# A change to a kernel

A Trainium2 kernel in raw Bass. Each change is traced through the code before it is run; then its result is given, and at the end why.

## The inputs

From the reference program:

~~~python
kernel_name = 'mk_seq_postln_d1_jaxref_r2_db3043'
_drawn_inputs = setup_inputs
def setup_inputs(seed: int=0):
    np.random.seed(seed)
    _w = jnp.asarray
    def _L0_attn_setup():
        import jax, jax.numpy as jnp
        import numpy as np
        import math
        D_MODEL = 512
        NHEAD = 16
        M = 128
        D_K = D_MODEL // NHEAD
        EPS = 1e-06
        def create_orf(key, d_k, m):
            k1, k2 = jax.random.split(key)
            n_blocks = math.ceil(m / d_k)
            blocks = jax.random.normal(k1, (n_blocks, d_k, d_k), dtype=jnp.float32)
            q, _ = jnp.linalg.qr(blocks)
            scale = jnp.linalg.norm(jax.random.normal(k2, (m, d_k), dtype=jnp.float32), axis=1)
            return scale[:, None] * q.reshape(-1, d_k)[:m]
        def feature_map(x, orf):
            m, d_k = orf.shape
            proj = x @ orf.T / d_k ** 0.25
            norm = jnp.sum(x * x, axis=-1, keepdims=True) / (2.0 * math.sqrt(d_k))
            return (jnp.exp(proj - norm) + EPS) / math.sqrt(m)
        key = jax.random.key(seed)
        ks = jax.random.split(key, 10)
        s = 1.0 / math.sqrt(D_MODEL)
        inp = {'x': jax.random.normal(ks[0], (4, 2048, D_MODEL), dtype=jnp.float32)}
        names = ['q', 'k', 'v', 'o']
        for i, n in enumerate(names):
            inp[f'W{n}'] = jax.random.uniform(ks[1 + 2 * i], (D_MODEL, D_MODEL), dtype=jnp.float32, minval=-s, maxval=s)
            inp[f'b{n}'] = jax.random.uniform(ks[2 + 2 * i], (D_MODEL,), dtype=jnp.float32, minval=-s, maxval=s)
        inp['orf'] = create_orf(ks[9], D_K, M)
        return inp
    _L0_attn_in = _L0_attn_setup()
    def _L0_ffn_setup():
        import jax, jax.numpy as jnp
        import numpy as np
        EPS = 1e-05
        @jax.custom_vjp
        def ste_quantize(w):
            scale = jnp.maximum(jnp.mean(jnp.abs(w)), EPS)
            return jnp.clip(jnp.round(w / scale), -1.0, 1.0)
        def _ste_fwd(w):
            return (ste_quantize(w), None)
        def _ste_bwd(_, g):
            return (g,)
        ste_quantize.defvjp(_ste_fwd, _ste_bwd)
        key = jax.random.key(seed)
        k1, k2 = jax.random.split(key)
        x = jax.random.normal(k1, (8, 4096, 512), dtype=jnp.float32)
        weight = jax.random.normal(k2, (512, 512), dtype=jnp.float32) * 0.02
        return {'x': x, 'weight': weight}
    _L0_ffn_in = _L0_ffn_setup()
    _d = {'L0_attn_x': _L0_attn_in['x'], 'L0_attn_Wq': _L0_attn_in['Wq'], 'L0_attn_bq': _L0_attn_in['bq'], 'L0_attn_Wk': _L0_attn_in['Wk'], 'L0_attn_bk': _L0_attn_in['bk'], 'L0_attn_Wv': _L0_attn_in['Wv'], 'L0_attn_bv': _L0_attn_in['bv'], 'L0_attn_Wo': _L0_attn_in['Wo'], 'L0_attn_bo': _L0_attn_in['bo'], 'L0_attn_orf': _L0_attn_in['orf'], 'L0_ffn_weight': _L0_ffn_in['weight']}
    _x0 = _d['L0_attn_x']
    _d['L0_attn_x'] = jax.random.normal(jax.random.fold_in(jax.random.key(seed), 1), (8, 1024, 512), dtype=_x0.dtype)
    del _x0
    return _d
def setup_inputs(seed=0):
    import zlib
    import numpy as np
    out = dict(_drawn_inputs(seed))
    spreads = {}
    factors = {}
    for name, (base, spread) in spreads.items():
        noise = np.random.default_rng([zlib.crc32(name.encode()), seed]).standard_normal(out[name].shape)
        drawn = base * np.exp(spread * noise) if base else spread * noise
        out[name] = jnp.asarray(drawn.astype(out[name].dtype))
    for name, factor in factors.items():
        out[name] = (out[name] * factor).astype(out[name].dtype)
    return out
~~~

## The kernel

This version passes the check below. Parts that the changes do not touch are left out, as marked.

~~~python
import math
from contextlib import ExitStack
import concourse.bass as bass
from concourse import mybir
F32, F32R = mybir.dt.float32, mybir.dt.float32r
ACT, ALU = mybir.ActivationFunctionType, mybir.AluOpType
B, L, D, H, DH, M = 8, 1024, 512, 16, 32, 128
P = 128
KT = D // P
TT = L // P
HG = 4
NG = H // HG
NU = 2 * NG
HALF = L // 2
EPS, LN_EPS, W_EPS = 1e-6, 1e-5, 1e-5
C_EXP = DH ** -0.25
A_SQ = math.sqrt(1.0 / (2.0 * math.sqrt(DH)) / C_EXP)
QK = 3 * DH + 1
WARM = 24
KK = 2 * DH + 2
def is_key(u):
    return u % 2 == 0
def unit_stages(b, u):
    g = u // 2
    def later(k):
        n = NU * b + u + k
        return (n // NU, n % NU) if n < NU * B else None
    def project(unit, h, part):
        return [("P", *unit, h, part)] if unit else []
    def take(kind, unit, h):
        return [(kind, *unit, h)] if unit else []
    def f(*tiles):
        return [("F", b, u, n) for n in tiles]
    def xt(*tiles):
        return [("XT", b + 1, t) for t in tiles] if b + 1 < B else []
    two, three = later(2), later(3)
    p = [project(two, 0, 1), project(two, 1, 0), project(two, 1, 1), project(three, 0, 0)]
    s0, s1, l0, l1, q0, q1 = (take(kind, two, h) for kind in "SLQ" for h in range(2))
    norm = [("N", *two)] if two else []
    lift = [("LIFT", *two), ("NL", *two)] if two else []
    if is_key(u):
        st = [[("ST", b - 1, t)] if u == 0 and b else [] for t in (TT - 2, TT - 1)]
        half = [("G", b, g, r) for r in range(4)]
        if u == 0:
            seq = f(0, 1) + p[1] + s0 + l0 + f(2, 3) + q0 + st[0] + p[2] + f(4, 5) + half + s1 + l1 + f(6, 7) + q1 + norm + lift
            seq += st[1] + p[3]
        else:
            seq = f(0, 1) + p[0] + f(2, 3) + p[1] + s0 + l0 + f(4, 5) + q0 + half + p[2] + f(6, 7) + s1 + l1 + q1 + norm + lift + p[3]
        if u == 0 and b == 0:
            seq += [("WA", 0, k) for k in range(KT)]
        if u == 2 and b == 0:
            seq += [("WF", 0, 1)]
        if u == 2 and 0 < b < B - 1:
            seq += [("LX", b + 1, t) for t in range(4)]
        return seq
    kv = [("G", b, g, r) for r in range(4, 8)]
    if u < NU - 1:
        seq = p[0] + f(0, 1)
        if u == 1 and b == 0:
            seq += [("WS", 0)]
        if b + 1 == B and u == NU - 3:
            seq += p[1] + s0 + l0 + kv + f(2, 3) + p[2] + f(4, 5) + s1 + q0 + [("KVT", b, g)] + f(6, 7) + l1 + [("GG", b, g, 0)] + q1 + norm + lift
            seq += [("GG", b, g, 1), ("R", b, g, 0)] + [("LR", b, t) for t in range(4)]
        elif u < NU - 3:
            seq += kv + f(2, 3) + p[1] + [("KVT", b, g)] + s0 + l0 + f(4, 5) + p[2] + f(6, 7) + s1 + q0 + [("GG", b, g, 0)]
            seq += l1 + p[3] + [("R", b, g, 0), ("GG", b, g, 1)] + q1 + norm + lift
        else:
            seq += xt(0) + kv + f(2, 3) + p[1] + [("KVT", b, g)] + s0 + l0 + xt(1, 2) + f(4, 5) + xt(3)
            seq += [("LX", b + 1, t) for t in range(4, TT) if b + 1 < B] + p[2] + [("GG", b, g, 0), ("R", b, g, 0)] + q0
            seq += s1 + xt(4) + f(6, 7) + xt(5) + l1 + p[3] + xt(6, 7) + [("GG", b, g, 1)] + q1 + norm + lift
            seq += [("LR", b, t) for t in range(4)]
        seq += [("R", b, g, 1)] if b + 1 < B or u < NU - 3 else []
        if u == 1 and b == 0:
            seq += [("WF", 0, 0)]
        if u == 3 and b == 0:
            seq.insert(seq.index(("L", 0, 5, 0)) + 1, ("WF", 0, 2))
            seq += [("WF", 0, 3)] + [("LX", 1, t) for t in range(4)]
        return seq
    if b + 1 == B:
        seq = [("AG", b, k, 0) for k in range(3)] + f(0, 1, 2) + kv + f(3) + [("KVT", b, g)] + f(4, 5) + [("A", b, 0), ("A", b, 1)]
        seq += [("OK", b, 0, k) for k in range(3)] + [("R", b, g - 1, 1), ("GG", b, g, 0), ("R", b, g, 0, 0), ("AG", b, g, 0, 0)] + f(6, 7)
        seq += [("OK", b, 1, k) for k in range(3)]
        seq += [("R", b, g, 0, 1), ("AG", b, g, 0, 1), ("OK", b, 0, 3), ("LN", b, 0), ("OK", b, 1, 3), ("LN", b, 1), ("A", b, 2), ("A", b, 3)]
        seq += [("GG", b, g, 1)] + [("OK", b, 2, k) for k in range(KT)] + [("LN", b, 2), ("Y", b, 0), ("A", b, 4)]
        return seq + [("LR", b, t) for t in range(4, TT)]
    v0 = [("V", b + 1, 0)] if two else []
    seq = p[0] + f(0, 1) + kv + f(2, 3) + p[1] + [("KVT", b, g)] + s0 + l0 + f(4, 5) + [("GG", b, g, 0)] + q0 + [("R", b, g, 0, 0)]
    seq += p[2] + f(6, 7) + s1 + l1 + [("A", b, 0), ("A", b, 1)] + v0 + [("R", b, g, 0, 1), ("GG", b, g, 1)]
    return seq + [("LR", b, t) for t in range(4, TT)]
def last_output_stages(b):
    def o(t, *chunks):
        return [("OK", b, t, k) for k in chunks or range(KT)]
    g = NG - 1
    seq = o(3) + [("AG", b, k, 1) for k in range(3)] + [("R", b, g, 1, 0), ("AG", b, g, 1, 0), ("YT", b, 0), ("LN", b, 3), ("Y", b, 1)]
    seq += [("A", b, 5)] + o(4, 0, 1, 2) + [("YT", b, 1), ("FF", b, 0), ("R", b, g, 1, 1), ("AG", b, g, 1, 1), ("Y", b, 2)]
    seq += [("A", b, 6), ("A", b, 7)]
    for t in range(4, TT):
        seq += o(t, 3) + [("LN", b, t)] + (o(t + 1, 0, 1, 2) if t + 1 < TT else []) + [("YT", b, t - 2), ("ST", b, t - 4), ("Y", b, t - 1), ("FF", b, t - 3)]
    seq += [("YT", b, TT - 2), ("ST", b, TT - 4), ("Y", b, TT - 1), ("FF", b, TT - 3), ("YT", b, TT - 1), ("FF", b, TT - 2)]
    return seq + [("ST", b, TT - 3), ("FF", b, TT - 1), ("ST", b, TT - 2), ("ST", b, TT - 1)]
def output_stages(b):
    more = b + 1 < B
    if not more:
        return last_output_stages(b)
    def v(t):
        return [("V", b + 1, t)]
    seq = [("O", b, 0), ("LN", b, 0), ("A", b, 2), ("R", b, NG - 1, 1, 0), ("O", b, 1), ("LN", b, 1), ("Y", b, 0), ("A", b, 3)]
    seq += [("O", b, 2), ("YT", b, 0), ("LN", b, 2), ("Y", b, 1)] + v(1) + [("FF", b, 0), ("YT", b, 1)]
    for t in range(3, TT):
        seq += ([("A", b, t + 1)] if t + 1 < TT else []) + [("O", b, t), ("LN", b, t), ("Y", b, t - 1), ("ST", b, t - 3)]
        seq += [("FF", b, t - 2)] + v(t - 1) + [("YT", b, t - 1)]
        if t == 3:
            seq += [("R", b, NG - 1, 1, 1)]
        if t == 4:
            seq += [("Q", b + 1, 1, 1), ("N", b + 1, 1)]
    seq += [("Y", b, TT - 1)] + v(TT - 1) + [("FF", b, TT - 2), ("ST", b, TT - 3), ("YT", b, TT - 1)]
    return seq + [("P", b + 1, 2, 0, 0), ("P", b + 1, 2, 0, 1), ("LIFT", b + 1, 1), ("FF", b, TT - 1), ("NL", b + 1, 1)]
def projected(u, h):
    return [("P", 0, u, h, 0), ("P", 0, u, h, 1), ("S", 0, u, h), ("L", 0, u, h), ("Q", 0, u, h)]
def first(kind, *tiles):
    return [(kind, 0, t) for t in tiles]
PROLOGUE = [("W", 0, 0, 0), ("W", 0, 0, 1)] + first("XT", 0) + [("W", 0, 0, 2), ("W", 0, 0, 3)] + first("LW", 1)
PROLOGUE += first("XT", 1, 2, 3) + first("V", 0) + first("W", 1) + first("LW", 2)
PROLOGUE += first("XT", 4) + first("V", 1) + first("XT", 5, 6, 7) + first("V", 2) + [("C", 0, 0), ("C", 0, 1)] + first("V", 3)
PROLOGUE += projected(0, 0)[:4] + [("W", 0, 2, 0), ("W", 0, 2, 1)] + projected(0, 1)[:4] + [("W", 0, 2, 2), ("W", 0, 2, 3)]
PROLOGUE += first("V", 4) + [("Q", 0, 0, 0), ("Q", 0, 0, 1), ("N", 0, 0), ("LIFT", 0, 0), ("NL", 0, 0)]
PROLOGUE += projected(1, 0) + first("V", 5) + projected(1, 1) + [("N", 0, 1), ("LIFT", 0, 1), ("NL", 0, 1)] + first("V", 6)
PROLOGUE += [("BO", 0)] + first("W", 3) + first("V", 7) + first("LW", 3) + [("P", 0, 2, 0, 0), ("P", 0, 2, 0, 1)]
SCHEDULE = list(PROLOGUE)
for _b in range(B):
    for _u in range(NU):
        SCHEDULE += unit_stages(_b, _u)
    SCHEDULE += output_stages(_b)
RING = {"V": (0, 1), "P": (0, 1), "O": (0, 1), "FF": (0, 1), "F": (2, 3, 4), "YT": (2, 3, 4)}
def ring(stage):
    if stage[0] == "OK":
        return (0, 1) if stage[2] < 2 else (0, 1, 2, 3, 4)
    if stage[0] in ("YT", "FF") and stage[1] + 1 == B:
        return (0, 1, 2, 3, 4)
    return RING.get(stage[0])
def bank_uses(seq):
    at = {stage: n for n, stage in enumerate(seq)}
    last = [(-1, None)] * 5
    held, out = {}, []
    for n, stage in enumerate(seq):
        if stage[0] in ("S", "L"):
            out.append((held[("P", *stage[1:], 0)], None))
        elif stage[0] == "LN":
            out.append((held.get(("O", *stage[1:]), held.get(("OK", *stage[1:], 0))), None))
        elif stage[0] == "P" and stage[4]:
            out.append((held[(*stage[:4], 0)], None))
        elif stage[0] == "OK" and stage[3]:
            out.append((held[(*stage[:3], 0)], None))
        elif ring(stage) is None:
            out.append((None, None))
        else:
            bank = min(ring(stage), key=lambda k: last[k][0])
# ... lines 158 to 162 left out
def attention_kernel(nc, x, xt, wq, wk, wv, wo, wff, bias, bo, orf, out):
    x_tiles = x.rearrange("b (t p) d -> b t p d", p=P)
    xt_tiles = xt.rearrange("b t p (k c) -> b t p k c", k=KT)
    out_tiles = out.rearrange("b (t p) d -> b t p d", p=P)
    ctx = ExitStack()
    with ctx:
        def sb(name, shape, dt=F32):
            return ctx.enter_context(nc.sbuf_tensor(name, shape, dt))
        def sem(name):
            return ctx.enter_context(nc.semaphore(name))
        WH = {w: sb(f"W{w}_hi", [P, KT, D], F32R) for w in "qkvo"}
        WL = {w: sb(f"W{w}_lo", [P, KT, D], F32R) for w in "qkvo"}
        WT3 = sb("W_ternary", [P, KT, D], F32R)
        XH, XL = sb("x_hi", [P, KT, L], F32R), sb("x_lo", [P, KT, L], F32R)
        VA = sb("values_then_attention", [P, TT, D])
        ST = sb("stacks", [P, 2, 4 * L], F32R)
        EH, EL = sb("unit_hi", [P, 2, L], F32R), sb("unit_lo", [P, 2, L], F32R)
        SQ = sb("squares", [P, L])
        FE = sb("features", [P, 8, HG, M + 1])
        XR = sb("rows", [P, 4, D])
        BO = sb("out_bias", [P, D])
        ident = sb("ident", [P, P])
        WQS = sb("orf_query", [P, HG, M], F32R)
        MA = sb("orf_key_a", [P, 2 * M], F32R)
        MB = sb("orf_key_b", [P, 2, 2 * M], F32R)
        ones = sb("ones", [P, P])
        KVS = sb("kv_ksum", [P, 2, 2 * P])
        KVT = sb("kv_ksum_t", [P, 2 * P])
        TQ, NT = sb("squares_turned", [P, HALF]), sb("norms_turned", [P, DH])
        NN = sb("norm_rows", [P, 2, 2, DH], F32R)
        DR = sb("den", [P, 2, HALF])
        DT = sb("dens_turned", [P, 16 * (DH + 2)])
        cols = sb("cols", [P, 128])
        def col(a, n=1):
            return cols[:, a:a + n]
        BC, ABC, BVC = col(0, NU), col(NU, NU), col(2 * NU, KT)
        EPSL, EXPO, EV = col(21), col(22), col(23)
        NSUM = col(96, DH)
        SC, HS, NHS = col(25), col(26), col(27)
        RSUM, CC, WSUM = col(28, 2 * NG), col(36, 2 * NG), col(44, KT)
        turned = DT[:, :].rearrange("p (a c) -> p a c", c=DH + 2)
        by_token = [col(64 + 16 * h, 16) for h in range(2)]
        stats = sb("stats", [P, 2, 4, 12])
        def ln(kind, t, a, n=1):
            return stats[:, kind, t % 4, a:a + n]
        PS = [ctx.enter_context(nc.psum_tensor(f"ps{i}", [P, 512], F32)) for i in range(8)]
        ND, DN = PS[5:7], PS[7]
        class Signal:
            def __init__(self, name, per, credit=0, step=1):
                self.sem, self.per, self.credit, self.step = sem(name), per, credit, step
            def nth(self, batch, k):
                return (self.credit + k + batch * self.per) * self.step
        t_v, t_p = Signal("v_done", TT), Signal("p_done", 2 * NU)
        t_kvt = Signal("kvt_done", NG, 1)
        t_f, t_g, t_gg = Signal("f_done", 8 * NU, 9), Signal("g_done", 8 * NG), Signal("gg_done", 2 * NG, 1)
        t_o, t_yt, t_ff = Signal("o_done", TT), Signal("yt_done", TT), Signal("ff_done", TT, 1)
        a_xhi, a_v, a_p = Signal("x_hi_ready", TT), Signal("v_ready", TT), Signal("unit_hi_sq_ready", 4 * NU)
        a_exp, a_kc = Signal("features_ready", 8 * NU), Signal("kv_copied", 3 * NG)
        a_c = Signal("eps_sums_ready", 2 * NG)
        a_ahi = Signal("a_hi_ready", TT)
        a_y, a_yhi, a_out = Signal("y_ready", TT), Signal("y_hi_ready", TT), Signal("out_ready", TT)
        v_xlo, v_plo, v_n = Signal("x_lo_ready", 4, 4), Signal("unit_lo_ready", 2 * NU), Signal("norms_ready", 3 * NU, 2)
        v_sq, v_ns = Signal("squares_read", 2 * NU, 2), Signal("squares_summed", 2 * NU, 2)
        v_ks = Signal("features_added", 7 * NG)
        v_kvc = Signal("kv_ready", NG)
        v_dt, v_dr = Signal("den_turned", 2 * NG, 1), Signal("den_steps", 2 * 2 * NG)
        v_rc, v_a = Signal("reciprocal_ready", 2 * NG, 0, 2), Signal("attention_ready", 2 * NG, 2, 2)
        v_alo, v_ylo = Signal("a_lo_ready", TT, TT), Signal("y_lo_ready", TT, 2)
        v_ln = [Signal("ln1_steps", 3 * TT, 1), Signal("ln2_steps", 3 * TT, 4)]
# ... lines 232 to 239 left out
        def x_split(b, t):
            if b == 0:
                return v_xlo.sem, t + 1
            return (v_xlo.sem, v_xlo.nth(b, t + 1)) if t < 4 else (g_xlo.sem, g_xlo.nth(b - 1, t - 3))
        KEY_LIFTS, QUERY_LIFTS = 10, 12
        lifted = [Signal("keys_lifted", NG * KEY_LIFTS, 1, 16), Signal("queries_lifted", NG * QUERY_LIFTS, 1, 16)]
        n_lifted = [Signal("norms_lifted_even", HG * NG, 0, 16), Signal("norms_lifted_odd", HG * NG, 0, 16)]
        def unit_lifted(eng, b, u):
            sig, count = lifted[u % 2], (KEY_LIFTS if is_key(u) else QUERY_LIFTS) * (u // 2 + 1)
            eng.wait_ge(sig.sem, sig.nth(b, count))
        def norms_lifted(eng, b, u):
            sig = n_lifted[u % 2]
            if b or u >= 0:
                eng.wait_ge(sig.sem, sig.nth(b, HG * (u // 2 + 1)))
        s_ld, s_k, s_act, s_pool = (sem(n) for n in ("setup_loaded", "setup_consts", "setup_w_hi", "setup_ones"))
        s_wlo, s_chain, s_cols, s_orf = (sem(n) for n in ("setup_w_lo", "setup_chain", "setup_columns", "setup_orf"))
        s_bvo, s_bo, s_abs, s_sum, s_scale, s_tern = (sem(n) for n in (
            "setup_bias_product", "setup_bias", "setup_w_abs", "setup_w_sum", "setup_w_scale", "setup_ternary"))
# ... lines 258 to 267 left out
        def x_stage(b, t):
            flat = XR[:, t % 4, :] if b else VA[:, t, :]
            return flat.rearrange("p (k c) -> p k c", k=KT)
        def normed(b, t):
            return XR[:, t % 4, :] if b + 1 < B else VA[:, t, :]
        last_hi, last_lo = (X[:, :, :].rearrange("p k (s d) -> p (k s) d", d=D) for X in (XH, XL))
        def group_tokens(g, at):
            t0, n = (4 * at[0], 4) if len(at) == 1 else (4 * at[0] + 2 * at[1], 2)
            return slice(t0, t0 + n), slice(P * g, P * (g + 1))
        def turned_rows(b, t):
            if b + 1 < B:
                return ST[:, 1, 2048:2560], ST[:, 1, 2560:3072]
            return last_hi[:, t, :], last_lo[:, t, :]
        def x_rows(t):
            return XR[:, t, :].rearrange("p (a m) -> p a m", a=HG) if t < 4 else FE[:, t - 4, :, 0:M]
# ... lines 283 to 295 left out
        BANKING = bank_uses(SCHEDULE)
        def steps():
            for stage, (bank, old) in zip(SCHEDULE, BANKING):
                ps = None if bank is None else PS[bank]
                yield stage[0], stage[1], stage[2:], ps, old
        block = ctx.enter_context(nc.Block())
        @block.sync
        def _(sp):
            def by_chunk(w):
                return w.rearrange("p (k o) -> p k o", k=KT)
            def load_x(b, t):
                sp.dma_start(x_stage(b, t), xt_tiles[b, t]).then_inc(d_xl[t].sem, 16)
# ... lines 308 to 319 left out
            def wait(semaphore, value):
                sp.wait_ge(semaphore, value)
                sp.sem_inc(s_pin, 1)
            def load_rows(b, t):
                sp.dma_start(x_rows(t), x_tiles[b, t].rearrange("p (a m) -> p a m", a=HG)).then_inc(d_xr[t].sem, 16)
            for kind, b, at, _, _ in steps():
                if kind == "LW":
                    n = at[0]
                    if n < 3:
                        wait(s_wlo, 4 * n)
                    else:
                        wait(s_wlo, 16)
                        wait(s_bvo, 1)
                    dst, src = ((raw["q"], wq), (raw["o"], wo), (raw_ff, wff))[n - 1]
# ... lines 334 to 343 left out
                elif kind == "LR":
                    t = at[0]
                    if t >= 4:
                        wait(t_gg.sem, t_gg.nth(b, 2 * NG))
                    elif b + 1 < B:
                        wait(*x_split(b + 1, t + 4))
# ... lines 350 to 386 left out
        def _(pool):
            filled = [1]
            def fill_where(t, base, pattern, cm, fill):
                pool.wait_ge(s_k, filled[0])
                filled[0] += 1
                nc.gpsimd.affine_select(out=t, in_=t, compare_op=ALU.not_equal, fill=fill, base=base,
                                        pattern=pattern, channel_multiplier=cm).then_inc(s_k, 1)
# ... lines 394 to 405 left out
            nc.gpsimd.memset(masks[3 * DH:QK], -1.0).then_inc(s_k, 1)
            pool.wait_ge(s_wlo, 12)
            nc.gpsimd.memset(FE[:, :, :, M:M + 1], 1.0).then_inc(s_pool, 1)
            def layer_scale(k, b, t):
                sig, n = g_ln[k], 3 * t
                pool.wait_ge(v_ln[k].sem, v_ln[k].nth(b, 3 * t + 3))
                nc.gpsimd.tensor_scalar(ln(k, t, 8), ln(k, t, 7), LN_EPS, None, ALU.add).then_inc(sig.sem, 1)
                pool.wait_ge(sig.sem, sig.nth(b, n + 1))
                nc.gpsimd.tensor_tensor(ln(k, t, 10), ln(k, t, 8), EXPO, ALU.pow).then_inc(sig.sem, 1)
                pool.wait_ge(sig.sem, sig.nth(b, n + 2))
                nc.gpsimd.tensor_scalar(ln(k, t, 11), ln(k, t, 6), ln(k, t, 10), -1.0, ALU.mult, ALU.mult).then_inc(sig.sem, 1)
            def wait(semaphore, value):
                pool.wait_ge(semaphore, value)
                pool.sem_inc(s_pin, 1)
            def lift_norms(b, u):
                slot = ST[:, u % 2, :].bitcast(F32)
                wait(t_f.sem, t_f.nth(b, 8 * (u - 1)))
                if u == 1:
                    wait(t_ff.sem, t_ff.nth(b, 0))
                wait(v_n.sem, v_n.nth(b, 3 * u + 3))
                for h in range(HG):
                    for part in range(1):
                        row, c = (2 * DH + 2 * part + h % 2, L * (2 + h // 2)) if is_key(u) else (3 * DH + part, L * h)
                        pool.dma_start(slot[row:row + 1, c:c + L].rearrange("o (t c) -> o t c", c=DH),
                                       NN[DH * h:DH * (h + 1), u % 2, part, :].bitcast(F32)).then_inc(n_lifted[u % 2].sem, 16)
            for kind, b, at, _, _ in steps():
                t = at[0] if at else 0
                if kind == "NL":
                    lift_norms(b, t)
                elif kind == "XT" and b and t >= 4:
                    c = slice(P * t, P * (t + 1))
                    pool.wait_ge(a_xhi.sem, a_xhi.nth(b, t + 1))
                    nc.gpsimd.tensor_tensor(XL[:, :, c], x_stage(b, t), XH[:, :, c].bitcast(F32),
                                            ALU.subtract).then_inc(g_xlo.sem, 1)
                elif kind == "A":
                    pool.wait_ge(d_xr[t].sem, d_xr[t].nth(b, 1))
                    if b + 1 == B and t < 2:
                        pool.wait_ge(v_kvc.sem, v_kvc.nth(b, NG))
                    elif b + 1 == B and t < 4:
                        pool.wait_ge(v_glo.sem, v_glo.nth(0, 5))
# ... lines 446 to 453 left out
        def _(act):
            for sig in d_st:
                act.sem_inc(sig.sem, sig.credit * sig.step)
            act.dma_start(BC, bias[:, 0:NU]).then_inc(s_ld, 16)
            act.dma_start(BVC, bias[:, NU:NU + KT]).then_inc(s_ld, 16)
            act.dma_start(orf_t, orf).then_inc(s_ld, 16)
            def split_hi(b, t):
                act.wait_ge(v_a.sem, v_a.nth(b, 6 + t // 4) + t % 4 // 2 + 1)
                if t < 2:
                    act.wait_ge(t_f.sem, t_f.nth(b, 8 * NU))
                else:
                    act.wait_ge(t_o.sem, t_o.nth(b, t - 1))
                nc.scalar.activation(ST[:, 1, D * (t % 2):D * (t % 2 + 1)], VA[:, t, :], ACT.Copy).then_inc(a_ahi.sem, 1)
            def apply_norm(k, b, t):
                act.wait_ge(g_ln[k].sem, g_ln[k].nth(b, 3 * t + 3))
                row = normed(b, t)
                nc.scalar.activation(row, row, ACT.Identity, scale=ln(k, t, 10), bias=ln(k, t, 11))\
                    .then_inc((a_y, a_out)[k].sem, 1)
            for kind, b, at, ps, _ in steps():
                u = at[0] if at else 0
                if kind == "W":
                    if u:
                        act.wait_ge(s_w[u - 1], 16)
                    for k in at[1:] or range(KT):
                        if u == 0:
                            act.wait_ge(s_wv[k], 16)
                        w = "vkqo"[u]
                        nc.scalar.activation(WH[w][:, k, :], raw[w][:, k, :], ACT.Copy).then_inc(s_act, 1)
                elif kind == "WA":
                    act.wait_ge(s_w[3], 16)
                    nc.scalar.activation(WT3[:, u, :], raw_ff[:, u, :], ACT.Abs, accum_out=WSUM[:, u:u + 1]).then_inc(s_abs, 1)
                elif kind == "XT":
                    act.wait_ge(d_xl[u].sem, d_xl[u].nth(b, 1))
                    if b:
                        act.wait_ge(t_p.sem, t_p.nth(b - 1, 2 * NU - 1 + u // 4))
                    nc.scalar.activation(XH[:, :, P * u:P * (u + 1)], x_stage(b, u), ACT.Copy).then_inc(a_xhi.sem, 1)
                elif kind == "V":
                    act.wait_ge(t_v.sem, t_v.nth(b, u + 1))
                    act.wait_ge(v_alo.sem, v_alo.nth(b, u + 1 - TT))
                    nc.scalar.activation(VA[:, u, :], ps[:, :], ACT.Copy).then_inc(a_v.sem, 1)
                elif kind == "S":
                    h, half = at[1], slice(HALF * at[1], HALF * (at[1] + 1))
                    if b == 0 and u == 0 and h == 0:
                        act.wait_ge(s_cols, 1)
                    act.wait_ge(t_p.sem, t_p.nth(b, 2 * u + h + 1))
                    if h == 0:
                        unit_lifted(act, b, u - 2)
                    nc.scalar.activation(EH[:, u % 2, half], ps[:, :], ACT.Identity, bias=BC[:, u:u + 1]).then_inc(a_p.sem, 1)
                    act.wait_ge(v_sq.sem, v_sq.nth(b, 2 * (u - 1) + h + 1))
                    nc.scalar.activation(SQ[:, half], ps[:, :], ACT.Square, bias=ABC[:, u:u + 1],
                                         scale=A_SQ).then_inc(a_p.sem, 1)
                elif kind == "F":
# ... lines 506 to 531 left out
                elif kind == "KVT":
                    act.wait_ge(a_kc.sem, a_kc.nth(b, 3 * u + 3))
                    act.wait_ge(v_dr.sem, v_dr.nth(b, 4 * u))
                    nc.scalar.activation(turned[:, :, DH], RSUM[:, 2 * u + 1:2 * u + 2].broadcast_to([P, 16]), ACT.Copy,
                                         scale=EPS).then_inc(a_c.sem, 1)
                    nc.scalar.activation(CC[:, 2 * u:2 * u + 1], RSUM[:, 2 * u:2 * u + 1], ACT.Copy, scale=EPS).then_inc(a_c.sem, 1)
                elif kind == "A" and b + 1 < B:
                    split_hi(b, u)
                elif kind == "AG":
                    tiles, c = group_tokens(u, at[1:])
                    if len(at) == 2:
                        act.wait_ge(v_a.sem, v_a.nth(b, 2 * u + at[1] + 1))
                        act.wait_ge(t_p.sem, t_p.nth(b, 2 * NU))
                    else:
                        act.wait_ge(v_a.sem, v_a.nth(b, 2 * u + at[1]) + at[2] + 1)
# ... lines 547 to 559 left out
        def _(dve):
# ... lines 561 to 563 left out
            def link(ins):
                chain[0] += 1
                ins.then_inc(s_chain, 1)
                dve.wait_ge(s_chain, chain[0])
            def constant_columns():
                dve.wait_ge(s_k, 5)
                dve.wait_ge(s_ld, 16 * 3)
                nc.vector.tensor_scalar(ABC, BC, A_SQ, None, ALU.mult)
                for k in range(KT):
                    last = nc.vector.tensor_scalar(bv_rep[:, P * k:P * (k + 1)], ones[:, :], BVC[:, k:k + 1], None, ALU.mult)
                last.then_inc(s_cols, 1)
# ... lines 575 to 593 left out
            def weight_scale():
                dve.wait_ge(s_sum, 1)
                link(nc.vector.reduce_sum(SC, ND[1][:, 0:KT], axis=mybir.AxisListType.X))
                link(nc.vector.tensor_scalar(SC, SC, 1.0 / (D * D), W_EPS, ALU.mult, ALU.max))
                link(nc.vector.tensor_scalar(HS, SC, 0.5, None, ALU.mult))
                nc.vector.tensor_scalar(NHS, SC, -0.5, None, ALU.mult).then_inc(s_scale, 1)
            def ternary(k):
                dve.wait_ge(s_scale, 1)
                link(nc.vector.tensor_scalar(WT3[:, k, :], raw_ff[:, k, :], NHS, None, ALU.is_lt))
                nc.vector.scalar_tensor_tensor(out=WT3[:, k, :], in0=raw_ff[:, k, :], scalar=HS, in1=WT3[:, k, :].bitcast(F32),
                                               op0=ALU.is_gt, op1=ALU.subtract).then_inc(s_tern, 1)
            def layer_stats(k, b, t, source):
                sig, row, n = v_ln[k], normed(b, t), 3 * t
                source().then_inc(sig.sem, 1)
                dve.wait_ge(sig.sem, sig.nth(b, n + 1))
                nc.vector.bn_stats(ln(k, t, 0, 6), row).then_inc(sig.sem, 1)
                dve.wait_ge(sig.sem, sig.nth(b, n + 2))
                dve.sem_inc(s_pin, 1)
                nc.vector.bn_aggr(ln(k, t, 6, 2), ln(k, t, 0, 6)).then_inc(sig.sem, 1)
            def add_features(b, g, r):
                if r == 0:
                    return
                dve.wait_ge(a_exp.sem, a_exp.nth(b, 16 * g + r + 1))
                total = DR[:, 0, :].rearrange("p (a m) -> p a m", a=HG)
                if r == 1:
                    dve.wait_ge(v_a.sem, v_a.nth(b, max(2 * g - 1, 0)))
                    ins = nc.vector.tensor_tensor(total, FE[:, 0, :, 0:M], FE[:, 1, :, 0:M], ALU.add)
                else:
                    dve.wait_ge(v_ks.sem, v_ks.nth(b, 7 * g + r - 1))
                    ins = nc.vector.tensor_tensor(total, total, FE[:, r, :, 0:M], ALU.add)
                ins.then_inc(v_ks.sem, 1)
            def split_lo(b, t):
                dve.wait_ge(a_ahi.sem, a_ahi.nth(b, t + 1))
                nc.vector.tensor_tensor(ST[:, 1, 1024 + D * (t % 2):1024 + D * (t % 2 + 1)], VA[:, t, :],
                                        ST[:, 1, D * (t % 2):D * (t % 2 + 1)].bitcast(F32), ALU.subtract).then_inc(v_alo.sem, 1)
            for kind, b, at, ps, _ in steps():
                u = at[0] if at else 0
                if kind == "W":
                    for k in at[1:] or range(KT):
                        w = "vkqo"[u]
                        dve.wait_ge(s_act, 4 * u + k + 1)
                        nc.vector.tensor_tensor(WL[w][:, k, :], raw[w][:, k, :], WH[w][:, k, :].bitcast(F32),
                                                ALU.subtract).then_inc(s_wlo, 1)
                elif kind == "C":
                    (constant_columns, constant_rows)[u]()
# ... lines 639 to 644 left out
                elif kind == "WF":
                    ternary(u)
                elif kind == "XT" and (b == 0 or u < 4):
                    dve.wait_ge(a_xhi.sem, a_xhi.nth(b, u + 1))
                    c = slice(P * u, P * (u + 1))
                    nc.vector.tensor_tensor(XL[:, :, c], x_stage(b, u), XH[:, :, c].bitcast(F32),
                                            ALU.subtract).then_inc(v_xlo.sem, 1)
                elif kind == "L":
                    h, half = at[1], slice(HALF * at[1], HALF * (at[1] + 1))
                    dve.wait_ge(a_p.sem, a_p.nth(b, 2 * (2 * u + h) + 2))
                    if h == 0:
                        unit_lifted(dve, b, u - 2)
                    nc.vector.scalar_tensor_tensor(out=EL[:, u % 2, half], in0=ps[:, :], scalar=BC[:, u:u + 1],
                                                   in1=EH[:, u % 2, half].bitcast(F32), op0=ALU.add,
                                                   op1=ALU.subtract).then_inc(v_plo.sem, 1)
                elif kind == "Q":
                    h, half = at[1], slice(HALF * at[1], HALF * (at[1] + 1))
                    n = 2 * u + h
                    dve.wait_ge(a_p.sem, a_p.nth(b, 2 * n + 2))
                    dve.wait_ge(v_ns.sem, v_ns.nth(b, n))
                    nc.vector.transpose(TQ[:, :], SQ[:, half]).then_inc(v_sq.sem, 1)
                    dve.wait_ge(v_sq.sem, v_sq.nth(b, n + 1))
                    if h == 0:
# ... lines 668 to 683 left out
                elif kind == "F" and is_key(u):
                    add_features(b, u // 2, at[1])
                elif kind == "GG":
                    g, h = u, at[1]
                    n, den = 2 * (2 * g + h), by_token[h]
                    dve.wait_ge(t_gg.sem, t_gg.nth(b, 2 * g + h + 1))
                    dve.wait_ge(v_a.sem, v_a.nth(b, 2 * g + h - 1))
                    nc.vector.transpose(turned[:, :, 0:DH], DN[:, :].rearrange("p (a c) -> p a c", c=DH)).then_inc(v_dt.sem, 1)
                    dve.wait_ge(v_dt.sem, v_dt.nth(b, 2 * g + h + 1))
                    dve.wait_ge(a_c.sem, a_c.nth(b, 2 * g + 2))
                    nc.vector.reduce_sum(den, turned[:, :, DH - 1:DH + 1], axis=mybir.AxisListType.X).then_inc(v_dr.sem, 1)
                    dve.wait_ge(v_dr.sem, v_dr.nth(b, n + 1))
                    nc.vector.reciprocal(den, den).then_inc(v_dr.sem, 1)
                elif kind == "R":
                    g, h = u, at[1]
                    dve.wait_ge(v_dr.sem, v_dr.nth(b, 2 * (2 * g + h) + 2))
                    parts = [at[2]] if len(at) > 2 else [0, 1]
                    t0, t1 = 2 * parts[0], 2 * parts[-1] + 2
                    den = DR[:, h, P * t0:P * t1]
                    n = HG * (t1 - t0)
                    of_tokens = by_token[h][:, HG * t0:HG * t1].unsqueeze(2).broadcast_to([P, n, DH])
                    nc.vector.transpose(den.rearrange("p (a c) -> p a c", c=DH), of_tokens).then_inc(v_rc.sem, len(parts))
                    dve.wait_ge(v_rc.sem, v_rc.nth(b, 2 * g + h) + parts[-1] + 1)
                    nc.vector.scalar_tensor_tensor(
                        out=VA[:, 4 * h + t0:4 * h + t1, P * g:P * (g + 1)],
                        in0=ND[h][:, P * t0:P * t1].rearrange("p (t c) -> p t c", c=P),
                        scalar=CC[:, 2 * g:2 * g + 1], in1=den.rearrange("p (t c) -> p t c", c=P),
                        op0=ALU.add, op1=ALU.mult).then_inc(v_a.sem, len(parts))
                elif kind == "A" and b + 1 < B:
                    split_lo(b, u)
                elif kind == "AG":
                    tiles, c = group_tokens(u, at[1:])
                    dve.wait_ge(a_ghi.sem, a_ghi.nth(0, groups.index(at) + 1))
                    nc.vector.tensor_tensor(last_lo[:, tiles, c], VA[:, tiles, c], last_hi[:, tiles, c].bitcast(F32),
                                            ALU.subtract).then_inc(v_glo.sem, 1)
                elif kind == "LN":
                    dve.wait_ge(t_o.sem, t_o.nth(b, u + 1))
                    dve.wait_ge(g_xb.sem, g_xb.nth(b, u + 1))
                    if u >= 4 and b + 1 < B:
                        dve.wait_ge(d_st[u % 4].sem, d_st[u % 4].nth(b, 1))
                    elif u >= 4:
                        dve.wait_ge(a_y.sem, a_y.nth(b, u - 3))
                    layer_stats(0, b, u, lambda: nc.vector.tensor_tensor(
                        normed(b, u).rearrange("p (a m) -> p a m", a=HG), ps[:, :].rearrange("p (a m) -> p a m", a=HG),
                        x_rows(u), ALU.add))
                elif kind == "YT":
                    dve.wait_ge(a_yhi.sem, a_yhi.nth(b, u + 1))
                    hi, lo = turned_rows(b, u)
                    nc.vector.tensor_tensor(lo, ps[:, :], hi.bitcast(F32), ALU.subtract).then_inc(v_ylo.sem, 1)
                elif kind == "FF":
                    dve.wait_ge(t_ff.sem, t_ff.nth(b, u + 1))
                    if u >= 4 and b + 1 == B:
                        dve.wait_ge(a_out.sem, a_out.nth(b, u - 3))
                    row = normed(b, u)
                    layer_stats(1, b, u, lambda: nc.vector.scalar_tensor_tensor(
                        out=row, in0=ps[:, :], scalar=SC, in1=row, op0=ALU.mult, op1=ALU.add))
        @block.tensor
        def _(pe):
            for sig in (t_kvt, t_f, t_gg, t_ff):
                pe.sem_inc(sig.sem, sig.credit)
            mm = nc.tensor.matmul
            pe.wait_ge(s_ones, 1)
            for _ in range(WARM):
                mm(DN[:, 0:P], ones[:, :], ones[:, :], start=True, stop=True)
            def products(out, terms):
                for n, (a, b) in enumerate(terms):
                    last = mm(out, a, b, start=(n == 0), stop=(n == len(terms) - 1))
                return last
            for kind, b, at, ps, old in steps():
                u = at[0] if at else 0
                if old is not None:
                    sig, value = old_bank(old)
                    pe.wait_ge(sig.sem, value)
                if kind == "BO":
                    pe.wait_ge(s_cols, 1)
                    pe.wait_ge(s_w[2], 16)
                    for k in range(KT):
                        last = mm(DN[:, :], bv_rep[:, P * k:P * (k + 1)], raw["o"][:, k, :], start=(k == 0), stop=(k == KT - 1))
                    last.then_inc(s_bvo, 1)
                elif kind == "WS":
                    pe.wait_ge(s_abs, KT)
                    mm(ND[1][:, 0:KT], ones[:, :], WSUM, start=True, stop=True).then_inc(s_sum, 1)
                elif kind == "V":
                    c = slice(P * u, P * (u + 1))
                    pe.wait_ge(*x_split(b, u))
                    for k in range(KT):
                        if b == 0 and u == 0:
                            pe.wait_ge(s_wlo, k + 1)
                        mm(ps[:, :], XH[:, k, c], WH["v"][:, k, :], start=(k == 0), stop=False)
                        mm(ps[:, :], XH[:, k, c], WL["v"][:, k, :], start=False, stop=False)
                        last = mm(ps[:, :], XL[:, k, c], WH["v"][:, k, :], start=False, stop=(k == KT - 1))
                    last.then_inc(t_v.sem, 1)
                elif kind == "P":
                    w, g, h, part = "kq"[u % 2], u // 2, at[1], at[2]
                    o, c = slice(P * g, P * (g + 1)), slice(HALF * h, HALF * (h + 1))
                    if u == 0 and part == 0:
                        pe.wait_ge(a_xhi.sem, a_xhi.nth(b, 4 * h + 4))
                    elif u == 0:
                        pe.wait_ge(*x_split(b, 4 * h + 3))
                    if b == 0 and u < 2 and h == 0:
                        pe.wait_ge(s_wlo, 7 + 4 * u + part)
                    terms = [t for k in range(KT) for t in ((WH[w][:, k, o], XH[:, k, c]), (WL[w][:, k, o], XH[:, k, c]))]
                    terms += [(WH[w][:, k, o], XL[:, k, c]) for k in range(KT)]
                    for n in range(6 * part, 6 * part + 6):
                        last = mm(ps[:, :], *terms[n], start=(n == 0), stop=(n == len(terms) - 1))
                    if part:
                        last.then_inc(t_p.sem, 1)
                elif kind == "F":
                    r = at[1]
                    if r == 0:
                        if b == 0 and u == 0:
                            pe.wait_ge(s_orf, 1)
                        unit_lifted(pe, b, u)
                        norms_lifted(pe, b, u)
                    slot = ST[:, u % 2, :]
                    if is_key(u):
                        for p in range(2):
                            at_a, at_b = L * p + P * r, L * (2 + p) + P * r
                            last = products(ps[:, 256 * p:256 * (p + 1)], [(slot[:, at_a:at_a + P], MA[:, :]),
                                                                          (slot[0:KK, at_b:at_b + P], MB[0:KK, p, :])])
                    else:
                        h, half = r % 4, r // 4
                        c = L * h + HALF * half
                        last = mm(ps[:, :], WQS[0:QK, h, :], slot[0:QK, c:c + HALF], start=True, stop=True)
                    last.then_inc(t_f.sem, 1)
                elif kind == "G":
                    r, kv = at[1], ND[0]
                    pe.wait_ge(a_exp.sem, a_exp.nth(b, 16 * u + r + 1))
                    if u == 0:
                        pe.wait_ge(a_v.sem, a_v.nth(b, r + 1))
                        if b == 0 and r == 0:
                            pe.wait_ge(s_pool, 1)
                    if r == 0:
                        pe.wait_ge(v_a.sem, v_a.nth(b, max(2 * u - 1, 0)))
                    for h in range(HG):
                        rows = slice(DH * h, DH * (h + 1))
                        last = mm(kv[rows, 0:M + 1], VA[:, r, P * u + DH * h:P * u + DH * (h + 1)], FE[:, r, h, :],
                                  start=(r == 0), stop=(r == 7), tile_position=(0, DH * h), skip_group_check=True)
                    if r == 7:
                        pe.wait_ge(v_ks.sem, v_ks.nth(b, 7 * u + 7))
                        for h in range(HG):
                            rows = slice(DH * h, DH * (h + 1))
                            last = mm(kv[rows, 2 * M:3 * M], ones[:, 0:DH], DR[:, 0, M * h:M * (h + 1)],
                                      start=False, stop=True, tile_position=(0, DH * h), skip_group_check=True)
                    last.then_inc(t_g.sem, 1)
                elif kind == "KVT":
                    pe.wait_ge(a_kc.sem, a_kc.nth(b, 3 * u + 3))
                    pe.wait_ge(v_dt.sem, v_dt.nth(b, 2 * u))
                    if b == 0 and u == 0:
                        pe.wait_ge(s_bo, 1)
                    nc.tensor.transpose(DN[:, 0:P], KVT[:, 0:M], ident[:, :])
                    nc.tensor.transpose(DN[:, P:2 * P], KVT[:, M:2 * M], ident[:, :]).then_inc(t_kvt.sem, 1)
                elif kind == "GG":
                    g, half = u, at[1]
                    if half == 0:
                        pe.wait_ge(v_kvc.sem, v_kvc.nth(b, g + 1))
                    else:
                        pe.wait_ge(v_a.sem, v_a.nth(b, 2 * g))
                        if b == 0 and g == 0:
                            pe.wait_ge(s_scale, 1)
                    pe.wait_ge(v_dt.sem, v_dt.nth(b, 2 * g + half))
                    pe.wait_ge(a_exp.sem, a_exp.nth(b, 16 * g + 8 + 4 * half + 4))
                    for bank, c in ((DN, P), (ND[half], 0)):
                        for h in range(HG):
                            last = mm(bank[DH * h:DH * (h + 1), :], KVS[:, g % 2, c + DH * h:c + DH * (h + 1)],
                                      FE[:, HG * half + h, :, 0:M], start=True, stop=True, tile_position=(0, DH * h))
                    last.then_inc(t_gg.sem, 1)
                elif kind == "O":
                    pe.wait_ge(a_ahi.sem, a_ahi.nth(b, u + 1))
                    if b == 0 and u == 0:
                        pe.wait_ge(s_wlo, 16)
                    ah = ST[:, 1, D * (u % 2):D * (u % 2 + 1)]
                    al = ST[:, 1, 1024 + D * (u % 2):1024 + D * (u % 2 + 1)]
                    for n, (k, w) in enumerate((k, w) for k in range(KT) for w in (WH["o"], WL["o"])):
                        mm(ps[:, :], ah[:, P * k:P * (k + 1)], w[:, k, :], start=(n == 0), stop=False)
                    pe.wait_ge(v_alo.sem, v_alo.nth(b, u + 1))
                    for k in range(KT):
                        last = mm(ps[:, :], al[:, P * k:P * (k + 1)], WH["o"][:, k, :], start=False, stop=(k == KT - 1))
                    last.then_inc(t_o.sem, 1)
                elif kind == "OK":
                    k = at[1]
                    part = (k, u // 4) if k < NG - 1 else (k, u // 4, u % 4 // 2)
                    pe.wait_ge(a_ghi.sem, a_ghi.nth(0, groups.index(part) + 1))
                    a_hi, a_lo = (X[:, u, P * k:P * (k + 1)] for X in (last_hi, last_lo))
                    mm(ps[:, :], a_hi, WH["o"][:, k, :], start=(k == 0), stop=False)
                    mm(ps[:, :], a_hi, WL["o"][:, k, :], start=False, stop=False)
                    pe.wait_ge(v_glo.sem, v_glo.nth(0, groups.index(part) + 1))
                    last = mm(ps[:, :], a_lo, WH["o"][:, k, :], start=False, stop=(k == KT - 1))
                    if k == KT - 1:
                        last.then_inc(t_o.sem, 1)
# ... lines 874 to 889 left out
def kernel(**inputs):
# ... lines 891 to 894 left out
    def given(name):
        return _np.ascontiguousarray(inputs["L0_" + name])
    def weight(name):
        return _np.ascontiguousarray(given(name).T.reshape(KT, P, D).transpose(1, 0, 2)).reshape(P, KT * D)
    def columns(name):
        return given(name).reshape(KT, P).T
    x = given("attn_x")
    xt = x.reshape(B, TT, P, KT, P).transpose(0, 1, 4, 3, 2).reshape(B, TT, P, KT * P)
    bias = _np.zeros((P, NU + KT), _np.float32)
    bias[:, 0:NU:2], bias[:, 1:NU:2], bias[:, NU:] = columns("attn_bk"), columns("attn_bq"), columns("attn_bv")
    laid_out = {"x": x, "x_t": xt, "Wq_t": weight("attn_Wq"), "Wk_t": weight("attn_Wk"), "Wv_t": weight("attn_Wv"),
                "Wo_t": weight("attn_Wo"), "ffn_t": weight("ffn_weight"), "bias_columns": bias, "bo": given("attn_bo"),
                "orf_t": _np.tile(given("attn_orf").T, (4, 1))}
    nc = _bacc.Bacc("TRN2", target_bir_lowering=False, num_devices=1, dynamic_dma_scratch_size=4096)
    arrays, args = {}, []
    for name, a in laid_out.items():
        a = _np.ascontiguousarray(a)
        arrays["in_" + name] = a
        args.append(nc.dram_tensor("in_" + name, a.shape, _mybir.dt.from_np(a.dtype), kind="ExternalInput").ap())
    args.append(nc.dram_tensor("out_0", (B, L, D), _mybir.dt.float32, kind="ExternalOutput").ap())
# ... lines 915 to 918 left out
~~~

## The check

Each version is built for the chip and then run in the instruction-level simulator with its race detector on. The run must end, and the outputs must be finite and agree with the reference within bounds. A version can fail by a data race, a semaphore race, a deadlock, NaN or inf, wrong values, a read of memory that it has not written, or a refusal by the build. The simulator fills memory that was never written with NaN and refuses most reads of bytes that still belong to an earlier tile.

## Change 1, to the kernel above

~~~diff
--- before.py
+++ after.py
@@ -20,6 +20,8 @@
 KK = 2 * DH + 2
 def is_key(u):
     return u % 2 == 0
+def joined(b, g):
+    return g < (NG - 1 if b + 1 < B else 1)
 def unit_stages(b, u):
     g = u // 2
     def later(k):
@@ -45,7 +47,8 @@
             seq = f(0, 1) + p[1] + s0 + l0 + f(2, 3) + q0 + st[0] + p[2] + f(4, 5) + half + s1 + l1 + f(6, 7) + q1 + norm + lift
             seq += st[1] + p[3]
         else:
-            seq = f(0, 1) + p[0] + f(2, 3) + p[1] + s0 + l0 + f(4, 5) + q0 + half + p[2] + f(6, 7) + s1 + l1 + q1 + norm + lift + p[3]
+            deferred, turned = ([("GG", b, g - 1, 1)], [("R", b, g - 1, 1)]) if joined(b, g - 1) else ([], [])
+            seq = p[0] + f(0, 1) + s0 + l0 + p[1] + f(2, 3) + deferred + half + f(4, 5) + turned + q0 + p[2] + f(6, 7) + s1 + l1 + q1 + norm + lift + p[3]
         if u == 0 and b == 0:
             seq += [("WA", 0, k) for k in range(KT)]
         if u == 2 and b == 0:
@@ -63,13 +66,12 @@
             seq += [("GG", b, g, 1), ("R", b, g, 0)] + [("LR", b, t) for t in range(4)]
         elif u < NU - 3:
             seq += kv + f(2, 3) + p[1] + [("KVT", b, g)] + s0 + l0 + f(4, 5) + p[2] + f(6, 7) + s1 + q0 + [("GG", b, g, 0)]
-            seq += l1 + p[3] + [("R", b, g, 0), ("GG", b, g, 1)] + q1 + norm + lift
+            seq += l1 + p[3] + [("R", b, g, 0)] + q1 + norm + lift
         else:
             seq += xt(0) + kv + f(2, 3) + p[1] + [("KVT", b, g)] + s0 + l0 + xt(1, 2) + f(4, 5) + xt(3)
             seq += [("LX", b + 1, t) for t in range(4, TT) if b + 1 < B] + p[2] + [("GG", b, g, 0), ("R", b, g, 0)] + q0
-            seq += s1 + xt(4) + f(6, 7) + xt(5) + l1 + p[3] + xt(6, 7) + [("GG", b, g, 1)] + q1 + norm + lift
+            seq += s1 + xt(4) + f(6, 7) + xt(5) + l1 + p[3] + xt(6, 7) + q1 + norm + lift
             seq += [("LR", b, t) for t in range(4)]
-        seq += [("R", b, g, 1)] if b + 1 < B or u < NU - 3 else []
         if u == 1 and b == 0:
             seq += [("WF", 0, 0)]
         if u == 3 and b == 0:
@@ -776,14 +778,16 @@
                 elif kind == "P":
                     w, g, h, part = "kq"[u % 2], u // 2, at[1], at[2]
                     o, c = slice(P * g, P * (g + 1)), slice(HALF * h, HALF * (h + 1))
-                    if u == 0 and part == 0:
+                    if u == 0 and part == 0 and b:
                         pe.wait_ge(a_xhi.sem, a_xhi.nth(b, 4 * h + 4))
-                    elif u == 0:
+                    elif u == 0 and part == int(b > 0):
                         pe.wait_ge(*x_split(b, 4 * h + 3))
                     if b == 0 and u < 2 and h == 0:
-                        pe.wait_ge(s_wlo, 7 + 4 * u + part)
-                    terms = [t for k in range(KT) for t in ((WH[w][:, k, o], XH[:, k, c]), (WL[w][:, k, o], XH[:, k, c]))]
-                    terms += [(WH[w][:, k, o], XL[:, k, c]) for k in range(KT)]
+                        pe.wait_ge(s_wlo, 6 + 4 * u + 2 * part)
+                    terms = [t for k in range(KT) for t in (
+                        (WH[w][:, k, o], XH[:, k, c]), (WL[w][:, k, o], XH[:, k, c]), (WH[w][:, k, o], XL[:, k, c]))]
+                    if b and u == 0:
+                        terms = [t for n, t in enumerate(terms) if n % 3 < 2] + terms[2::3]
                     for n in range(6 * part, 6 * part + 6):
                         last = mm(ps[:, :], *terms[n], start=(n == 0), stop=(n == len(terms) - 1))
                     if part:
~~~

### Trace

1. The diff in order.
 - New `joined(b, g)`: true for g < 3 when b < 7, and for g < 1 when b = 7.
 - Key units u = 2, 4, 6: `p[0]`, `s0`, `l0`, `p[1]` and `half` move. `("GG", b, g-1, 1)` enters before `half` and `("R", b, g-1, 1)` after `f(4, 5)`, both only where `joined(b, g - 1)`. This touches DN, ND[1], FE[4..7], DR[:, 1] and t_gg, v_dt, v_dr, v_rc, v_a.
 - Query units with `u < NU - 3`: `("GG", b, g, 1)` goes.
 - Query unit 5 for b < 7: `("GG", b, g, 1)` goes.
 - The line adding `("R", b, g, 1)` when `b + 1 < B or u < NU - 3` goes.
 - `P` on the PE: changed waits (a_xhi, x_split, s_wlo) and changed term order.

2. `P` at b = 0. The terms now go hi·hi, lo·hi, hi·lo for each k, so part 0 (n 0..5) covers k = 0, 1 and part 1 covers k = 2, 3. DVE raises s_wlo once per chunk: v gives 1..4, k 5..8, q 9..12. For u = 0, part 0 waits 6 and part 1 waits 8. For u = 1 the waits are 10 and 12. Each covers its two WL chunks, and each WL chunk was computed from the finished WH chunk. XL is now read in part 0: `elif u == 0 and part == int(b > 0)` gives `x_split(0, 4h+3)`, which is v_xlo ≥ 4 or 8. An XL tile is written after its XH tile, so that wait covers both. Closed.

3. `P` at b > 0, u = 0. `terms` becomes the eight n % 3 < 2 entries and then `terms[2::3]`. Part 0 reads only XH and waits on a_xhi. Part 1 takes two XH terms and four XL terms, and waits on x_split. At u = 1 and later XL is read in part 0 too. Does anything order that? P(b, 0, 0, 1) and P(b, 0, 1, 1) precede P(b, 1, 0, 0) on the PE queue, in unit 6 as p[0], p[2] and then p[3], and both took the x_split waits. All twelve products appear once, with start at n = 0 and stop at n = 11. Closed.

4. Moved `p[0]`, `s0`, `l0` in key units. At unit 2, p[0] is P(b, 4, 0, 1); its part 0 was p[3] of unit 1. S(4, 0) waits for t_p and for `unit_lifted(act, b, 2)`, and LIFT of unit 2 was issued in unit 0. No cycle shows. The bank assignment for the new order comes from bank_uses and old_bank, which are partly left out.

5. The deferred GG for b < 7, taking g = 1 at unit 2. PE waits v_a.nth(b, 0), v_dt.nth(b, 1) and a_exp.nth(b, 16). DVE's GG(b, 0, 0) stood in unit 1, so v_dt is reachable. It writes DN and ND[1], while `half` writes ND[0] after v_a.nth(b, 1), which is R(b, 0, 0), also in unit 1. DVE's feature sum uses DR[:, 0] and the delayed R(b, 0, 1) uses DR[:, 1], so these do not meet. ACT at KVT(b, 1) waits v_dr.nth(b, 4), which covers both steps of GG(b, 0, 1) before `turned[:, :, DH]` is rewritten. KVS has two slots by g % 2, so group 0's slot is intact. The key features r = 4..7 overwrite FE[4..7], which the deferred GG reads. ACT's F waits are left out, but PE issues the GG before F(4), and a wait on t_gg there could be met. Nothing printed fails.

6. Does every GG and R still appear once per batch? For b = 3:
 - GG(0,1), GG(1,1) and GG(2,1) come from units 2, 4 and 6; the matching Rs come with them.
 - GG(3,1) comes from unit 7, with its two R parts in output_stages.
 - The half-0 pairs are in units 1, 3, 5 and 7.
 That is eight GGs, matching t_gg's per = 8. Complete.

7. The same count for b = 7:
 - Unit 1 (g = 0): GG(0,0), R(0,0).
 - Unit 2: joined(7, 0) is 0 < 1, true: GG(0,1), R(0,1).
 - Unit 3 (g = 1) takes the `u < NU - 3` branch: GG(1,0), R(1,0), and no half 1 any more.
 - Unit 4: joined(7, 1) is 1 < 1, false, so `deferred, turned` are ([], []).
 - Unit 5 takes the `b + 1 == B and u == NU - 3` branch: GG(2,0), GG(2,1), R(2,0) only.
 - Unit 6: joined(7, 2) is false. Unit 7 gives R(2,1) and group 3, except its two R(3,1) parts, which are in last_output_stages.
 GG(7, 1, 1) and R(7, 1, 1) occur nowhere. The removed lines used to supply both.

8. Follow the missing increments. v_dt has credit 1 and per 8. Before GG(7,2,0), DVE has raised it for 56 GGs in batches 0..6 and for three in batch 7 (0,0; 0,1; 1,0). With the credit that is 1 + 56 + 3 = 60. PE at KVT(7, 2) in unit 5 executes `pe.wait_ge(v_dt.sem, v_dt.nth(b, 2 * u))`, which is 1 + 4 + 56 = 61. Could a later DVE GG supply it? DVE's next is GG(7,2,0), which waits t_gg.nth(7, 5) = 1 + 5 + 56 = 62. PE has raised t_gg to 1 + 56 + 3 = 60, and its own GG(7,2,0) stands behind the blocked KVT on the same queue. PE therefore never passes 61.

9. ACT confirms it. At KVT(7, 2) it waits v_dr.nth(7, 8) = 120, while v_dr stands at 112 + 6 = 118. Nothing before these waits can fill the gap. Does G(7, 2, 0) block sooner? It waits v_a.nth(7, 3) = (2 + 3 + 56) · 2 = 122. The Rs give 112 + 6, plus a credit of 4, which is 122, so it passes. Any unseen t_gg wait in ACT's F could only stop things earlier in the same way.

10. Weighing. The projection reordering and the deferral in batches 0..6 show no fault in the printed waits; the F waits and part of the bank assignment are unseen. The last batch loses one GG and one R for group 1 because `joined` stops at 1 while the query unit 3 branch no longer issues half 1. PE, ACT and DVE then wait on counts that cannot be reached, on every schedule. A race around FE in the unseen lines is only possible. The forecast is a deadlock in batch 7, at unit 5 at the latest.

Verdict before the run: it deadlocks (chance of passing: 3 in 100).

### Result

The version deadlocked.

~~~text
DeadlockException: Deadlock detected!
simulate(): machine quiescent with 38 timeline(s) still parked — deadlock:
  core 0 I-11122: parked on SemWait { wait: SyncWait { sync_type: semaphore, id: 112, ant_name: Some("features_ready"), wait_mode: sem_ge_imm, wait_value: Some(485), wait_reg: None }, receive_overhead_ns: 11 }
  core 0 I-1510: parked on SemWait { wait: SyncWait { sync_type: semaphore, id: 103, ant_name: Some("f_done"), wait_mode: sem_ge_imm, wait_value: Some(497), wait_reg: None }, receive_overhead_ns: 0 }
  core 0 I-19899: parked on SemWait { wait: SyncWait { sync_type: semaphore, id: 112, ant_name: Some("features_ready"), wait_mode: sem_ge_imm, wait_value: Some(485), wait_reg: None }, receive_overhead_ns: 29 }
~~~

## Trying a fix

Step 7 found the missing GG(7, 1, 1) and R(7, 1, 1). `features_ready` 485 = 448 + 37 is feature r = 4 of unit 4; `f_done` 497 = 9 + 448 + 40 is that unit's end. ACT likely stopped there, awaiting the lost GG in a left-out `F` wait.

~~~diff
--- before.py
+++ after.py
@@ -22,5 +22,5 @@
     return u % 2 == 0
 def joined(b, g):
-    return g < (NG - 1 if b + 1 < B else 1)
+    return g < (NG - 1 if b + 1 < B else NG - 2)
 def unit_stages(b, u):
     g = u // 2
~~~

Unit 4 of batch 7 now issues GG(7, 1, 1) and R(7, 1, 1), as batches 0 to 6 do, so eight GGs stand in the batch and KVT(7, 2) finds `v_dt` at 61 and `v_dr` at 120. Group 2 stays in unit 5 and its R in unit 7, so nothing is doubled. The risk is a fault in the later stages of batch 7, which the stop hid, or a race around FE in left-out waits; both seem small. Chance of passing: 88 in 100.

The patched version passed the check.

The patched version passed, so the pair for group 1 is present in batch 7 and no later fault showed there; it was not run on a chip. The patch cures the fault and gives up nothing of the change: group 1 of the last batch is now deferred to unit 4 as in the other batches. Of group 2 only R(7, 2, 1) stands in unit 7; R(7, 2, 0) is in unit 5. That ACT was the engine that stopped first, at a wait in the left-out `F` lines, remains a guess.

## Why change 1 failed

The rule is plain semaphore arithmetic from the code: a `wait_ge` on a count that nothing raises never ends. Before the change, unit 3 issued `("GG", b, g, 1)` in every batch and the line after the branches added `("R", b, g, 1)` under a condition that unit 3 always met, so the pair could not be lost. A chip would hang too (not run); the Trainium skill's page on debugging hangs lists unsatisfiable semaphore waits as a cause.

The trace in hindsight. The forecast was right. Step 7 decided it, by listing batch 7 unit by unit. The totals in steps 8 and 9, 60 against 61 for v_dt, 118 against 120 for v_dr and 122 for v_a, recount correctly.

Step 8 places the stop too late: "PE at KVT(7, 2) in unit 5 executes" its wait. The F tiles of unit 4 were never all finished, so PE had not reached unit 5. Step 9's ACT wait at KVT(7, 2) lies equally beyond the stop, though that step allowed for an earlier one through "Any unseen t_gg wait in ACT's F". Steps 5 and 9 leaned on those left-out lines. The first run shows that batches 0 to 6 did not block with the deferral, and the patched version passed with it in batch 7 for group 1 too.

To carry over. When a change moves stages of a static schedule behind a predicate, list every (batch, group, half) for the last batch as well as a middle one, and check that the branch that drops a stage and the branch that adds it agree in every case, however their conditions are written.
